# Reworking the delta (softplus) prologue: absolute value taken straight from PSUM on ScalarE, with the B/C projection and prologue steps reordered on three engines

A Trainium2 kernel in raw Bass, reviewed for correctness before it was run.

## The reference

~~~python
import numpy as np
import jax
import jax.numpy as jnp
def _softmax(x, axis=-1):
    return jax.nn.softmax(x, axis=axis)
def _gelu(x):
    return jax.nn.gelu(x, approximate=True)
def _silu(x):
    return jax.nn.silu(x)
def _sigmoid(x):
    return jax.nn.sigmoid(x)
def _layernorm(x, axis=-1, eps=1e-05):
    m = jnp.mean(x, axis=axis, keepdims=True)
    v = jnp.var(x, axis=axis, keepdims=True)
    return (x - m) / jnp.sqrt(v + eps)
def _scatter_add(tgt, idx, src, axis=0):
    return tgt.at[idx].add(src)
def _segment_sum(src, seg, n):
    return jax.ops.segment_sum(src, seg, n)
kernel_name = 'mk_seq_postln_d1_jaxref_r8_ddb7d6'
def setup_inputs(seed: int=0):
    np.random.seed(seed)
    _w = jnp.asarray
    def _L0_attn_setup():
        import jax, jax.numpy as jnp
        import numpy as np
        EPS = 1e-06
        N_HEADS = 4
        N_KV = 2
        def rmsnorm(x, w):
            xf = x.astype(jnp.float32)
            n = jax.lax.rsqrt(jnp.mean(jnp.square(xf), axis=-1, keepdims=True) + EPS)
            return (xf * n).astype(x.dtype) * w
        def selective_scan(x, delta, A, Bp, Cp, D_skip):
            Bb, L, D = x.shape
            N = A.shape[1]
            def step(h, inp):
                x_t, d_t, B_t, C_t = inp
                dA = jnp.exp(d_t[:, :, None] * A)
                h = dA * h + d_t[:, :, None] * B_t[:, None, :] * x_t[:, :, None]
                y_t = jnp.sum(h * C_t[:, None, :], axis=-1)
                return (h, y_t)
            h0 = jnp.zeros((Bb, D, N), x.dtype)
            xs = (x.transpose(1, 0, 2), delta.transpose(1, 0, 2), Bp.transpose(1, 0, 2), Cp.transpose(1, 0, 2))
            _, ys = jax.lax.scan(step, h0, xs)
            return ys.transpose(1, 0, 2) + x * D_skip
        def mamba_block(x, norm_m_w, in_proj_w, conv_w, conv_b, x_proj_w, dt_w, dt_b, A_log, D_skip, out_proj_w):
            d_inner = conv_w.shape[0]
            d_conv = conv_w.shape[-1]
            d_state = (x_proj_w.shape[0] - 1) // 2
            residual = x
            xn = rmsnorm(x, norm_m_w)
            xz = xn @ in_proj_w.T
            x_ssm, z = jnp.split(xz, 2, axis=-1)
            xc = x_ssm.transpose(0, 2, 1)
            xc = jax.lax.conv_general_dilated(xc, conv_w, window_strides=(1,), padding=[(d_conv - 1, 0)], feature_group_count=d_inner, dimension_numbers=('NCH', 'OIH', 'NCH')) + conv_b[None, :, None]
            x_ssm = jax.nn.silu(xc.transpose(0, 2, 1))
            ssm_p = x_ssm @ x_proj_w.T
            Bp = ssm_p[..., :d_state]
            Cp = ssm_p[..., d_state:2 * d_state]
            dt_raw = ssm_p[..., -1:]
            delta = jax.nn.softplus(dt_raw @ dt_w.T + dt_b)
            A = -jnp.exp(A_log)
            y = selective_scan(x_ssm, delta, A, Bp, Cp, D_skip)
            y = y * jax.nn.silu(z)
            return residual + y @ out_proj_w.T
        def attention_block(x, norm_attn_w, q_w, k_w, v_w, o_w, norm_ffn_w, gate_w, up_w, down_w):
            B, L, D = x.shape
            head_dim = D // N_HEADS
            scale = head_dim ** (-0.5)
            residual = x
            xn = rmsnorm(x, norm_attn_w)
            q = (xn @ q_w.T).reshape(B, L, N_HEADS, head_dim).transpose(0, 2, 1, 3)
            k = (xn @ k_w.T).reshape(B, L, N_KV, head_dim).transpose(0, 2, 1, 3)
            v = (xn @ v_w.T).reshape(B, L, N_KV, head_dim).transpose(0, 2, 1, 3)
            hpg = N_HEADS // N_KV
            k = jnp.repeat(k, hpg, axis=1)
            v = jnp.repeat(v, hpg, axis=1)
            attn = jnp.einsum('bhqd,bhkd->bhqk', q, k) * scale
            causal = jnp.triu(jnp.ones((L, L), dtype=bool), k=1)
            attn = jnp.where(causal[None, None], -jnp.inf, attn)
            attn = jax.nn.softmax(attn, axis=-1)
            out = jnp.einsum('bhqk,bhkd->bhqd', attn, v)
            out = out.transpose(0, 2, 1, 3).reshape(B, L, D) @ o_w.T
            x = residual + out
            residual = x
            xn = rmsnorm(x, norm_ffn_w)
            x_ffn = jax.nn.silu(xn @ gate_w.T) * (xn @ up_w.T) @ down_w.T
            return residual + x_ffn
        key = jax.random.key(seed)
        ks = jax.random.split(key, 16)
        d_model, d_state, d_conv, expand = (128, 16, 4, 2)
        d_inner = d_model * expand
        head_dim = d_model // N_HEADS
        ffn_h = int(d_model * 2.667)
        B, L = (4, 256)
        s = 0.02
        def rn(k, shape):
            return jax.random.normal(k, shape, jnp.float32) * s
        return {'x': jax.random.normal(ks[0], (B, L, d_model), jnp.float32), 'norm_m_w': jnp.ones(d_model, jnp.float32), 'in_proj_w': rn(ks[1], (d_inner * 2, d_model)), 'conv_w': rn(ks[2], (d_inner, 1, d_conv)), 'conv_b': jnp.zeros(d_inner, jnp.float32), 'x_proj_w': rn(ks[3], (d_state * 2 + 1, d_inner)), 'dt_w': rn(ks[4], (d_inner, 1)), 'dt_b': jnp.zeros(d_inner, jnp.float32), 'A_log': jnp.log(jnp.broadcast_to(jnp.arange(1, d_state + 1, dtype=jnp.float32), (d_inner, d_state))), 'D_skip': jnp.ones(d_inner, jnp.float32), 'out_proj_w': rn(ks[5], (d_model, d_inner)), 'norm_attn_w': jnp.ones(d_model, jnp.float32), 'q_w': rn(ks[6], (d_model, d_model)), 'k_w': rn(ks[7], (head_dim * N_KV, d_model)), 'v_w': rn(ks[8], (head_dim * N_KV, d_model)), 'o_w': rn(ks[9], (d_model, d_model)), 'norm_ffn_w': jnp.ones(d_model, jnp.float32), 'gate_w': rn(ks[10], (ffn_h, d_model)), 'up_w': rn(ks[11], (ffn_h, d_model)), 'down_w': rn(ks[12], (d_model, ffn_h))}
    _L0_attn_in = _L0_attn_setup()
    def _L0_ffn_setup():
        import jax, jax.numpy as jnp
        import numpy as np
        N_EMBD = 128
        N_STATE = 512
        key = jax.random.key(seed)
        k_x, k_w1, k_b1, k_w2, k_b2 = jax.random.split(key, 5)
        x = jax.random.normal(k_x, (4, 256, N_EMBD), dtype=jnp.float32)
        w1 = jax.random.normal(k_w1, (N_EMBD, N_STATE), dtype=jnp.float32) * (1.0 / np.sqrt(N_EMBD))
        b1 = jax.random.normal(k_b1, (N_STATE,), dtype=jnp.float32) * 0.02
        w2 = jax.random.normal(k_w2, (N_STATE, N_EMBD), dtype=jnp.float32) * (1.0 / np.sqrt(N_STATE))
        b2 = jax.random.normal(k_b2, (N_EMBD,), dtype=jnp.float32) * 0.02
        return {'x': x, 'w1': w1, 'b1': b1, 'w2': w2, 'b2': b2}
    _L0_ffn_in = _L0_ffn_setup()
    _d = {'L0_attn_x': _L0_attn_in['x'], 'L0_attn_norm_m_w': _L0_attn_in['norm_m_w'], 'L0_attn_in_proj_w': _L0_attn_in['in_proj_w'], 'L0_attn_conv_w': _L0_attn_in['conv_w'], 'L0_attn_conv_b': _L0_attn_in['conv_b'], 'L0_attn_x_proj_w': _L0_attn_in['x_proj_w'], 'L0_attn_dt_w': _L0_attn_in['dt_w'], 'L0_attn_dt_b': _L0_attn_in['dt_b'], 'L0_attn_A_log': _L0_attn_in['A_log'], 'L0_attn_D_skip': _L0_attn_in['D_skip'], 'L0_attn_out_proj_w': _L0_attn_in['out_proj_w'], 'L0_attn_norm_attn_w': _L0_attn_in['norm_attn_w'], 'L0_attn_q_w': _L0_attn_in['q_w'], 'L0_attn_k_w': _L0_attn_in['k_w'], 'L0_attn_v_w': _L0_attn_in['v_w'], 'L0_attn_o_w': _L0_attn_in['o_w'], 'L0_attn_norm_ffn_w': _L0_attn_in['norm_ffn_w'], 'L0_attn_gate_w': _L0_attn_in['gate_w'], 'L0_attn_up_w': _L0_attn_in['up_w'], 'L0_attn_down_w': _L0_attn_in['down_w'], 'L0_ffn_w1': _L0_ffn_in['w1'], 'L0_ffn_b1': _L0_ffn_in['b1'], 'L0_ffn_w2': _L0_ffn_in['w2'], 'L0_ffn_b2': _L0_ffn_in['b2']}
    _x0 = _d['L0_attn_x']
    _d['L0_attn_x'] = jax.random.normal(jax.random.fold_in(jax.random.key(seed), 1), (2, 1024, 128), dtype=_x0.dtype)
    del _x0
    return _d
def reference(L0_attn_x, L0_attn_norm_m_w, L0_attn_in_proj_w, L0_attn_conv_w, L0_attn_conv_b, L0_attn_x_proj_w, L0_attn_dt_w, L0_attn_dt_b, L0_attn_A_log, L0_attn_D_skip, L0_attn_out_proj_w, L0_attn_norm_attn_w, L0_attn_q_w, L0_attn_k_w, L0_attn_v_w, L0_attn_o_w, L0_attn_norm_ffn_w, L0_attn_gate_w, L0_attn_up_w, L0_attn_down_w, L0_ffn_w1, L0_ffn_b1, L0_ffn_w2, L0_ffn_b2):
    def _L0_attn_ref(x, norm_m_w, in_proj_w, conv_w, conv_b, x_proj_w, dt_w, dt_b, A_log, D_skip, out_proj_w, norm_attn_w, q_w, k_w, v_w, o_w, norm_ffn_w, gate_w, up_w, down_w):
        import jax, jax.numpy as jnp
        import numpy as np
        EPS = 1e-06
        N_HEADS = 4
        N_KV = 2
        def rmsnorm(x, w):
            xf = x.astype(jnp.float32)
            n = jax.lax.rsqrt(jnp.mean(jnp.square(xf), axis=-1, keepdims=True) + EPS)
            return (xf * n).astype(x.dtype) * w
        def selective_scan(x, delta, A, Bp, Cp, D_skip):
            Bb, L, D = x.shape
            N = A.shape[1]
            def step(h, inp):
                x_t, d_t, B_t, C_t = inp
                dA = jnp.exp(d_t[:, :, None] * A)
                h = dA * h + d_t[:, :, None] * B_t[:, None, :] * x_t[:, :, None]
                y_t = jnp.sum(h * C_t[:, None, :], axis=-1)
                return (h, y_t)
            h0 = jnp.zeros((Bb, D, N), x.dtype)
            xs = (x.transpose(1, 0, 2), delta.transpose(1, 0, 2), Bp.transpose(1, 0, 2), Cp.transpose(1, 0, 2))
            _, ys = jax.lax.scan(step, h0, xs)
            return ys.transpose(1, 0, 2) + x * D_skip
        def mamba_block(x, norm_m_w, in_proj_w, conv_w, conv_b, x_proj_w, dt_w, dt_b, A_log, D_skip, out_proj_w):
            d_inner = conv_w.shape[0]
            d_conv = conv_w.shape[-1]
            d_state = (x_proj_w.shape[0] - 1) // 2
            residual = x
            xn = rmsnorm(x, norm_m_w)
            xz = xn @ in_proj_w.T
            x_ssm, z = jnp.split(xz, 2, axis=-1)
            xc = x_ssm.transpose(0, 2, 1)
            xc = jax.lax.conv_general_dilated(xc, conv_w, window_strides=(1,), padding=[(d_conv - 1, 0)], feature_group_count=d_inner, dimension_numbers=('NCH', 'OIH', 'NCH')) + conv_b[None, :, None]
            x_ssm = jax.nn.silu(xc.transpose(0, 2, 1))
            ssm_p = x_ssm @ x_proj_w.T
            Bp = ssm_p[..., :d_state]
            Cp = ssm_p[..., d_state:2 * d_state]
            dt_raw = ssm_p[..., -1:]
            delta = jax.nn.softplus(dt_raw @ dt_w.T + dt_b)
            A = -jnp.exp(A_log)
            y = selective_scan(x_ssm, delta, A, Bp, Cp, D_skip)
            y = y * jax.nn.silu(z)
            return residual + y @ out_proj_w.T
        def attention_block(x, norm_attn_w, q_w, k_w, v_w, o_w, norm_ffn_w, gate_w, up_w, down_w):
            B, L, D = x.shape
            head_dim = D // N_HEADS
            scale = head_dim ** (-0.5)
            residual = x
            xn = rmsnorm(x, norm_attn_w)
            q = (xn @ q_w.T).reshape(B, L, N_HEADS, head_dim).transpose(0, 2, 1, 3)
            k = (xn @ k_w.T).reshape(B, L, N_KV, head_dim).transpose(0, 2, 1, 3)
            v = (xn @ v_w.T).reshape(B, L, N_KV, head_dim).transpose(0, 2, 1, 3)
            hpg = N_HEADS // N_KV
            k = jnp.repeat(k, hpg, axis=1)
            v = jnp.repeat(v, hpg, axis=1)
            attn = jnp.einsum('bhqd,bhkd->bhqk', q, k) * scale
            causal = jnp.triu(jnp.ones((L, L), dtype=bool), k=1)
            attn = jnp.where(causal[None, None], -jnp.inf, attn)
            attn = jax.nn.softmax(attn, axis=-1)
            out = jnp.einsum('bhqk,bhkd->bhqd', attn, v)
            out = out.transpose(0, 2, 1, 3).reshape(B, L, D) @ o_w.T
            x = residual + out
            residual = x
            xn = rmsnorm(x, norm_ffn_w)
            x_ffn = jax.nn.silu(xn @ gate_w.T) * (xn @ up_w.T) @ down_w.T
            return residual + x_ffn
        h = mamba_block(x, norm_m_w, in_proj_w, conv_w, conv_b, x_proj_w, dt_w, dt_b, A_log, D_skip, out_proj_w)
        return attention_block(h, norm_attn_w, q_w, k_w, v_w, o_w, norm_ffn_w, gate_w, up_w, down_w)
    def _L0_ffn_ref(x, w1, b1, w2, b2):
        import jax, jax.numpy as jnp
        import numpy as np
        N_EMBD = 128
        N_STATE = 512
        h = jax.nn.gelu(jnp.einsum('bse,eh->bsh', x, w1) + b1, approximate=False)
        return jnp.einsum('bsh,he->bse', h, w2) + b2
    x = L0_attn_x
    x = _layernorm(x + _L0_attn_ref(x, L0_attn_norm_m_w, L0_attn_in_proj_w, L0_attn_conv_w, L0_attn_conv_b, L0_attn_x_proj_w, L0_attn_dt_w, L0_attn_dt_b, L0_attn_A_log, L0_attn_D_skip, L0_attn_out_proj_w, L0_attn_norm_attn_w, L0_attn_q_w, L0_attn_k_w, L0_attn_v_w, L0_attn_o_w, L0_attn_norm_ffn_w, L0_attn_gate_w, L0_attn_up_w, L0_attn_down_w), axis=-1)
    x = _layernorm(x + _L0_ffn_ref(x, L0_ffn_w1, L0_ffn_b1, L0_ffn_w2, L0_ffn_b2), axis=-1)
    return x
_drawn_inputs = setup_inputs
def setup_inputs(seed=0):
    import zlib
    import numpy as np
    out = dict(_drawn_inputs(seed))
    spreads = {'L0_attn_norm_m_w': (1.0, 0.6),
     'L0_attn_conv_b': (0.0, 0.8),
     'L0_attn_dt_b': (0.0, 0.8),
     'L0_attn_D_skip': (1.0, 0.6),
     'L0_attn_norm_attn_w': (1.0, 0.6),
     'L0_attn_norm_ffn_w': (1.0, 0.6)}
    factors = {'L0_attn_in_proj_w': 8.0,
     'L0_attn_conv_w': 8.0,
     'L0_attn_x_proj_w': 8.0,
     'L0_attn_dt_w': 8.0,
     'L0_attn_A_log': 8.0,
     'L0_attn_out_proj_w': 8.0,
     'L0_attn_q_w': 8.0,
     'L0_attn_k_w': 8.0,
     'L0_attn_v_w': 8.0,
     'L0_attn_o_w': 8.0,
     'L0_attn_gate_w': 8.0,
     'L0_attn_up_w': 8.0,
     'L0_attn_down_w': 8.0,
     'L0_ffn_b1': 5.123,
     'L0_ffn_b2': 3.319}
    for name, (base, spread) in spreads.items():
        noise = np.random.default_rng([zlib.crc32(name.encode()), seed]).standard_normal(out[name].shape)
        drawn = base * np.exp(spread * noise) if base else spread * noise
        out[name] = jnp.asarray(drawn.astype(out[name].dtype))
    for name, factor in factors.items():
        out[name] = (out[name] * factor).astype(out[name].dtype)
    return out
~~~

## The kernel before

This version passed the check below.

Parts that the change does not touch are left out, as marked.

~~~python
import concourse.bass as bass
from concourse import mybir
from contextlib import ExitStack
BATCH, SEQ, D = 2, 1024, 128
DI, NSTATE, DCONV = 256, 16, 4
HEADS, KV, HD = 4, 2, 32
FFN, MLP = 341, 512
CT = 512
NC = SEQ // CT
NH = DI // 128
NS, DS = 4, 32
NG, DG = NSTATE // NS, DI // DS
QT = SEQ // 128
FM = [128, 128, FFN - 256]
MM = MLP // 128
EPS_RMS, EPS_LN = 1e-6, 1e-5
W_COLS = {"in": 512, "xp": 2 * 33, "nm": 1, "na": 1, "nf": 1, "cb": 2, "taps": DCONV, "dtw": 2, "dtb": 2, "dsk": 2,
          "b1": 4, "alog": 32, "out": 256, "q": 128, "k": 64, "v": 64, "o": 128, "gate": FFN,
          "up": FFN, "down": 384, "w1": 512, "w2": 512}
C_COLS = {"ident": 128, "center": 128, "mean": 128, "selD": 4 * 128, "sum": 32, "mask": 128, "ones": 128,
          "less1": 1, "less2": 1}
def offsets(cols):
# ... lines 23 to 27 left out
W_AT, W_ALL = offsets(W_COLS)
C_AT, C_ALL = offsets(C_COLS)
W_FIRST = W_AT["out"][0]
SIGNALS = {
    "a_ready": 1, "nega_ready": 1, "square_ready": 8, "meansq_ready": 8, "log_ready": 8, "rstd_ready": 8, "xn_ready": 2,
    "inproj_ready": 8, "tap_ready": 2 * DCONV, "tanh_ready": 8, "gated_ready": 8,
    "dtraw_ready": 2, "bcraw_ready": 2, "bc1_ready": 2, "bcrest_ready": 2, "bc2_ready": 2, "bcparts_ready": 2,
    "dtpre_ready": 4, "abs_ready": 2, "expabs_ready": 2, "log1p_ready": 2,
    "u_ready": 2, "resid_ready": 2, "relulog_ready": 2, "delta_ready": 2, "du0_ready": 1, "du1_ready": 1,
    "brep_ready": 4, "crep_ready": 4, "brep_stored": 4, "crep0_stored": 2, "crep1_stored": 2,
# ... lines 38 to 52 left out
def build(nc, x, wts, cst, convw, b2, out):
    fp32, bf16 = mybir.dt.float32, mybir.dt.bfloat16
    ALU, ACT, AX = mybir.AluOpType, mybir.ActivationFunctionType, mybir.AxisListType
    LN_EXP = "natural_log_exp_and_others"
    ctx = ExitStack()
    with ctx:
        def sb(name, shape, dt=fp32):
            return ctx.enter_context(nc.sbuf_tensor(name, shape, dt))
        def sem(name):
            return ctx.enter_context(nc.semaphore(name))
        w_sb = sb("w_sb", [128, W_ALL])
        c_sb = sb("c_sb", [128, C_ALL])
        def W(name, a=0, b=None):
            at, n = W_AT[name]
            return w_sb[:, at + a:at + (n if b is None else b)]
        def C(name):
            at, n = C_AT[name]
# ... lines 70 to 72 left out
        wconv_sb = sb("wconv_sb", [128, DCONV, 128])
        wbc_sb = sb("wbc_sb", [128, NH, 3, 32])
        wdt_sb = sb("wdt_sb", [128, NH, 128])
        wout_sb = sb("wout_sb", [128, NH, D])
        wq_sb = sb("wq_sb", [128, D])
        wk_sb = sb("wk_sb", [128, HEADS, HD])
# ... lines 79 to 83 left out
        nega_sb = sb("nega_sb", [128, DG * NG])
        cbh_sb = sb("cbh_sb", [128, NH])
        dskh_sb = sb("dskh_sb", [128, NH])
        identb = sb("identb", [128, 128], bf16)
        maskb = sb("maskb", [128, 128], bf16)
# ... lines 89 to 91 left out
        xn_sb = sb("xn_sb", [128, DCONV - 1 + SEQ])
        xs_sb = sb("xs_sb", [128, NC, NH, CT])
        zs_sb = sb("zs_sb", [128, NC, NH, CT])
        bc_sb = sb("bc_sb", [128, NC, CT], bf16)
        selbc_sb = sb("selbc_sb", [128, 32, 32], bf16)
        dt_sb = sb("dt_sb", [128, NC, NH, CT])
        e_sb = sb("e_sb", [128, NC, NH, CT])
        l_sb = sb("l_sb", [128, NC, NH, CT])
        delta_sb = sb("delta_sb", [128, NC, NH, CT])
        du_sb = sb("du_sb", [128, NC, NH, CT])
        brep_sb = sb("brep_sb", [128, NC, NG, CT])
        crep_sb = sb("crep_sb", [128, NC, NG, CT])
        NDEC, NDRV, NST, NHC = 6, 4, 12, 4
# ... lines 105 to 107 left out
        hc_sb = sb("hc_sb", [128, NHC, CT])
        y_sb = dt_sb
        convw_sb = decay_sb[:, 0:2, :].rearrange("p a t -> p (a t)").rearrange("p (j d) -> p j d", j=DCONV)
        v_sb, th_sb = drive_sb, state_sb[:, 0:4, :]
# ... lines 112 to 117 left out
        xn2_sb = e_sb[:, 0, :, :].rearrange("p a t -> p (a t)")
        attn_sb = l_sb[:, 1, :, :].rearrange("p a t -> p (a t)")
        vt_sb = sb("vt_sb", [128, QT, KV * HD])
        crep_b = crep_sb[:, :, :, :].rearrange("p c g t -> p (c g t)").bitcast(bf16)
# ... lines 122 to 126 left out
        Q_PARTS = [(0, 0, 1), (1, 0, 2)]
        K_PARTS = [(0, 1, 0), (1, 2, 0)]
# ... lines 129 to 145 left out
        ps = ctx.enter_context(nc.psum_tensor("ps", [128, 8 * CT], fp32))
        def bank(k, a=0, b=CT, rows=slice(0, 128)):
            return ps[rows, k * CT + a:k * CT + b]
        DU_BANK = [2, 6]
        XPROJ_BANK = [4, 6]
        B_BANK, C_BANK = [2, 0, 6, 6], [4, 4, 6, 6]
        IN_BANK = [0, 1, 3, 2, 0, 5, 5, 5]
        X_ORDER = [1, 0, 3, 2]
        SILU_ORDER = [0, 1, 3, 2]
        def banks(k, n, rows=slice(0, 128)):
            return ps[rows, k * CT:(k + n) * CT].rearrange("p (w t) -> p w t", w=n)
        OPROJ_BANK = [7, 6]
        ROW_BANK = [4, 0]
        MEANSQ = [4, 5, 4, 2, 7, 7, 6, 7, 1, 0]
# ... lines 160 to 167 left out
        S = {name: sem(name) for name in SIGNALS}
# ... lines 169 to 177 left out
        N_SETUP_DVE = 3
# ... lines 179 to 197 left out
        def _(pool):
# ... lines 199 to 202 left out
            nc.gpsimd.tensor_scalar(wbc_sb[:, :, :, :],
                                    W("xp").rearrange("p (h n) -> p h n", h=NH)[:, :, 0:32]
                                    .rearrange("p h (a n) -> p h a n", a=1).to_broadcast([128, NH, 3, 32]),
                                    0.5, 1.0, ALU.mult, ALU.mult)
            for h in range(NH):
                nc.gpsimd.tensor_scalar(wdt_sb[:, h, :], W("xp", 33 * h + 32, 33 * h + 33).to_broadcast([128, 128]),
                                        0.5, 1.0, ALU.mult, ALU.mult)
            nc.gpsimd.tensor_scalar(dskh_sb[:, :], W("dsk"), 0.5, 1.0, ALU.mult, ALU.mult)
            pool.wait_ge(consts_loaded, 16)
            for n, scale in ((0, 0.5), (1, 1.0)):
                last = nc.gpsimd.tensor_scalar(selbc_sb[:, 16 * n:16 * n + 16, :],
                                               C("sum")[:, 16 * n:16 * n + 16].rearrange("p (n a) -> p n a", a=1)
                                               .to_broadcast([128, 16, 32]), scale, 1.0, ALU.mult, ALU.mult)
            last.then_inc(setup_pool, 1)
            pool.wait_ge(rest_loaded, 16)
# ... lines 218 to 258 left out
        def _(act):
# ... lines 260 to 262 left out
            def rstd(count, k, eps):
                act.wait_ge(S["meansq_ready"], count("meansq_ready", k + 1))
                nc.scalar.activation(log_sb[:, k % 2, :], bank(MEANSQ[k]), ACT.Ln,
                                     bias=eps_sb[:, eps:eps + 1]).then_inc(S["log_ready"], 1)
                act.wait_ge(S["log_ready"], count("log_ready", k + 1))
                nc.scalar.activation(rstd_sb[:, k % 2, :], log_sb[:, k % 2, :], ACT.Exp,
                                     scale=-0.5).then_inc(S["rstd_ready"], 1)
            def first_squares(x_loads, k):
                act.wait_ge(x_loaded, x_loads)
                for c in range(NC):
                    squares(x_sb[:, c * CT:(c + 1) * CT], k + c)
            act.preload_act_table_set(LN_EXP)
            first_squares(16, 0)
            for c in range(NC):
                rstd(turns(0), c, 0)
            with act.Fori(0, BATCH) as b:
                count = turns(b)
                act.wait_ge(loaded, 32)
                nc.scalar.activation(a_sb[:, :], W("alog"), ACT.Exp).then_inc(S["a_ready"], 1)
                act.preload_act_table_set("exp_and_others")
                act.wait_ge(setup_dve, N_SETUP_DVE)
                def tanh_x(n):
                    u = SILU_ORDER[n]
                    if u % 2:
                        act.wait_ge(S["tap_ready"], count("tap_ready", DCONV * (u // 2 + 1)))
                        nc.scalar.activation(th_sb[:, u, :], v_sb[:, u, :], ACT.Tanh,
                                             scale=0.5).then_inc(S["tanh_ready"], 1)
                    else:
                        act.wait_ge(S["inproj_ready"], count("inproj_ready", u + 2))
                        nc.scalar.activation(v_sb[:, u, :], bank(IN_BANK[u]), ACT.Identity, bias=W("cb", 0, 1))
                        nc.scalar.activation(th_sb[:, u, :], bank(IN_BANK[u]), ACT.Tanh, scale=0.5,
                                             bias=cbh_sb[:, 0:1]).then_inc(S["tanh_ready"], 1)
                def tanh_z(u):
                    act.wait_ge(S["inproj_ready"], count("inproj_ready", u + 1))
                    nc.scalar.activation(zs_sb[:, u // 2 - 2, u % 2, :], bank(IN_BANK[u]), ACT.Tanh,
                                         scale=0.5).then_inc(S["tanh_ready"], 1)
                def bc_part1(c):
                    act.wait_ge(S["bcraw_ready"], count("bcraw_ready", c + 1))
                    nc.scalar.activation(bc1_sb[0:96, c, :], bank(XPROJ_BANK[c], rows=slice(0, 96)),
                                         ACT.Copy).then_inc(S["bc1_ready"], 1)
                def bc_part2(c):
                    act.wait_ge(S["bcrest_ready"], count("bcrest_ready", c + 1))
                    nc.scalar.activation(bc2_sb[0:96, c, :], bcrest_sb[0:96, c, :],
                                         ACT.Copy).then_inc(S["bc2_ready"], 1)
                def abs_exp(c, between=None):
                    act.wait_ge(S["dtpre_ready"], count("dtpre_ready", 2 * c + 2))
                    nc.scalar.activation(l_sb[:, c, :, :], dt_sb[:, c, :, :], ACT.Abs).then_inc(S["abs_ready"], 1)
                    if between:
                        between(c)
                    act.wait_ge(S["abs_ready"], count("abs_ready", c + 1))
                    nc.scalar.activation(e_sb[:, c, :, :], l_sb[:, c, :, :], ACT.Exp,
                                         scale=-1.0).then_inc(S["expabs_ready"], 1)
                def log1p(c):
                    act.wait_ge(S["expabs_ready"], count("expabs_ready", c + 1))
                    nc.scalar.activation(l_sb[:, c, :, :], e_sb[:, c, :, :], ACT.Ln,
                                         bias=C("ones")[:, 0:1]).then_inc(S["log1p_ready"], 1)
                def store_b(k):
                    c, g = k // 2, 2 * (k % 2)
                    act.wait_ge(S["brep_ready"], count("brep_ready", k + 1))
                    nc.scalar.activation(brep_sb[:, c, g:g + 2, :], banks(B_BANK[k], 2),
                                         ACT.Copy).then_inc(S["brep_stored"], 1)
                def store_c1(k):
                    act.wait_ge(S["crep_ready"], count("crep_ready", k + 1))
                    nc.scalar.activation(crep_sb[:, 1, 2 * (k % 2):2 * (k % 2) + 2, :], banks(C_BANK[k], 2),
                                         ACT.Copy).then_inc(S["crep1_stored"], 1)
                for n in range(2):
                    tanh_x(n)
                act.wait_ge(consts_loaded, 16)
                abs_exp(0)
                tanh_x(2)
                tanh_x(3)
                tanh_z(4)
                act.preload_act_table_set(LN_EXP)
                bc_part1(0)
                log1p(0)
                bc_part2(0)
                store_b(0)
                store_b(1)
                abs_exp(1, bc_part1)
                bc_part2(1)
                log1p(1)
                act.preload_act_table_set("exp_and_others")
                act.wait_ge(out_free, 16 * NC * b + 16)
                act.wait_ge(S["nega_ready"], count("nega_ready", 1))
                for i in range(64):
                    pr, c, ng, s = scan_tile(i)
                    if ng == 0:
                        act.wait_ge(S["drep_ready"], count("drep_ready", i // 8 + 1))
                    if i >= NDEC:
                        act.wait_ge(S["state_ready"], count("state_ready", i - NDEC + 1))
                    col = (2 * pr + s) * NG + ng
                    nc.scalar.activation(decay_sb[:, i % NDEC, :], bank(s), ACT.Exp,
                                         scale=nega_sb[:, col:col + 1]).then_inc(S["decay_ready"], 1)
                    if i == 1:
                        store_b(2)
                        tanh_z(5)
                    if i == 3:
                        store_c1(2)
                        store_b(3)
                    if i == 5:
                        store_c1(3)
                    if i == 9:
                        tanh_z(6)
                    if i == 16:
                        tanh_z(7)
                        act.preload_act_table_set(LN_EXP)
                def part1(c):
                    act.wait_ge(S["qk_ready"], count("qk_ready", c + 1))
                    nc.scalar.activation(part_sb[0][:, :, c * CT:(c + 1) * CT], banks(2 * c, 2),
                                         ACT.Copy).then_inc(S["part1_ready"], 1)
                def part2(c):
                    act.wait_ge(S["rest1_ready"], count("rest1_ready", c + 1))
                    nc.scalar.activation(part_sb[1][:, :, c * CT:(c + 1) * CT], rest_sb[:, c, :, :],
                                         ACT.Copy).then_inc(S["part2_ready"], 1)
# ... lines 377 to 408 left out
                def inverse_sum(c):
# ... lines 410 to 415 left out
                    nc.scalar.activation(rden_sb[:, c, :], log_sb[:, c, :], ACT.Exp,
                                         scale=-1.0).then_inc(S["rden_ready"], 1)
                max_rows(0)
                for v in range(16):
# ... lines 420 to 432 left out
                def gate_tanh(u):
# ... lines 434 to 437 left out
                    nc.scalar.activation(th_sb[rows, u % 4, :], bank(2 * (u % 3), rows=rows), ACT.Tanh,
                                         scale=0.5).then_inc(S["gtanh_ready"], 1)
                act.preload_act_table_set("exp_and_others")
                gate_tanh(0)
# ... lines 442 to 454 left out
                for u in range(8):
# ... lines 456 to 459 left out
                    nc.scalar.activation(gelu_sb[:, u // MM, m, :], bank(2 + u % 4), ACT.Gelu,
                                         bias=W("b1", m, m + 1)).then_inc(S["gelu_ready"], 1)
                act.preload_act_table_set(LN_EXP)
                for c in range(NC):
                    rstd(count, 8 + c, 0)
                for c in range(NC):
                    tiles = slice(4 * c, 4 * c + 4)
                    act.wait_ge(S["meanvar_ready"], count("meanvar_ready", 4 * c + 4))
                    nc.scalar.activation(lv_sb[:, tiles], mv_sb[:, tiles, 1], ACT.Ln,
                                         bias=eps_sb[:, 1:2]).then_inc(S["logvar_ready"], 1)
                    act.wait_ge(S["logvar_ready"], count("logvar_ready", c + 1))
                    nc.scalar.activation(rs2_sb[:, tiles], lv_sb[:, tiles], ACT.Exp,
                                         scale=-0.5).then_inc(S["rstd2_ready"], 1)
        @block.vector
        def _(dve):
# ... lines 475 to 477 left out
            dve.wait_ge(loaded, 32)
            nc.vector.tensor_scalar(win_sb[:, :], W("in"), W("nm"), None, ALU.mult).then_inc(setup_dve, 1)
            nc.vector.tensor_scalar(cbh_sb[:, :], W("cb"), 0.5, None, ALU.mult).then_inc(setup_dve, 1)
            dve.wait_ge(setup_dve, 2)
            for j in range(DCONV):
# ... lines 483 to 490 left out
                                            x_sb[:, c * CT:(c + 1) * CT], rstd_sb[:, c, :],
                                            ALU.mult).then_inc(S["xn_ready"], 1)
            first_norm(turns(0), 16, 0)
            with dve.Fori(0, BATCH) as b:
                count = turns(b)
                dve.wait_ge(setup_pool, 2)
                def convolve(c, taps):
                    for j in taps:
                        back = DCONV - 1 - j
                        lo = back if c == 0 else 0
                        v = v_sb[:, 2 * c + 1, lo:CT]
                        at = IN_BANK[2 * c + 1] * CT
                        raw = ps[:, at + lo - back:at + CT - back]
                        if back == 0:
                            dve.wait_ge(S["inproj_ready"], count("inproj_ready", 2 * c + 1))
                            nc.vector.tensor_scalar(v, raw, W("taps", j, j + 1), W("cb", 1, 2), ALU.mult,
                                                    ALU.add).then_inc(S["tap_ready"], 1)
                        else:
                            dve.wait_ge(S["tap_ready"], count("tap_ready", DCONV * c + back))
                            nc.vector.scalar_tensor_tensor(out=v, in0=raw, scalar=W("taps", j, j + 1), in1=v,
                                                           op0=ALU.mult, op1=ALU.add).then_inc(S["tap_ready"], 1)
                def gate_x(n):
                    u = SILU_ORDER[n]
                    dve.wait_ge(S["tanh_ready"], count("tanh_ready", n + 1))
                    nc.vector.scalar_tensor_tensor(out=xs_sb[:, u // 2, u % 2, :], in0=th_sb[:, u, :], scalar=1.0,
                                                   in1=v_sb[:, u, :], op0=ALU.add,
                                                   op1=ALU.mult).then_inc(S["gated_ready"], 1)
                def gate_z(u):
                    dve.wait_ge(S["tanh_ready"], count("tanh_ready", u + 1))
                    zs = zs_sb[:, u // 2 - 2, u % 2, :]
                    nc.vector.scalar_tensor_tensor(out=zs, in0=zs, scalar=1.0, in1=bank(IN_BANK[u]), op0=ALU.add,
                                                   op1=ALU.mult).then_inc(S["gated_ready"], 1)
                def dt(c):
                    dve.wait_ge(S["dtraw_ready"], count("dtraw_ready", c + 1))
                    for h in range(NH):
                        nc.vector.tensor_scalar(dt_sb[:, c, h, :], bank(XPROJ_BANK[c] + 1), W("dtw", h, h + 1),
                                                W("dtb", h, h + 1), ALU.mult, ALU.add).then_inc(S["dtpre_ready"], 1)
                def bc_rest(c):
                    dve.wait_ge(S["bc1_ready"], count("bc1_ready", c + 1))
                    nc.vector.scalar_tensor_tensor(out=bcrest_sb[0:96, c, :], in0=bc1_sb[0:96, c, :],
                                                   scalar=C("less1")[0:96, :],
                                                   in1=bank(XPROJ_BANK[c], rows=slice(0, 96)), op0=ALU.mult,
                                                   op1=ALU.add).then_inc(S["bcrest_ready"], 1)
                def bc_parts(c):
                    dve.wait_ge(S["bc2_ready"], count("bc2_ready", c + 1))
                    nc.vector.scalar_tensor_tensor(out=bc_sb[0:96, c, :], in0=bc2_sb[0:96, c, :],
                                                   scalar=C("less2")[0:96, :], in1=bcrest_sb[0:96, c, :],
                                                   op0=ALU.mult, op1=ALU.add).then_inc(S["bcparts_ready"], 1)
                def store_c0(k):
                    dve.wait_ge(S["crep_ready"], count("crep_ready", k + 1))
                    nc.vector.tensor_copy(crep_sb[:, 0, 2 * k:2 * k + 2, :],
                                          banks(C_BANK[k], 2)).then_inc(S["crep0_stored"], 1)
                def round_u(c):
                    dve.wait_ge(S["expabs_ready"], count("expabs_ready", c + 1))
                    nc.vector.tensor_scalar(u_sb[:, c, :, :], e_sb[:, c, :, :], 1.0, None,
                                            ALU.add).then_inc(S["u_ready"], 1)
                def residue(c):
                    dve.wait_ge(S["u_ready"], count("u_ready", c + 1))
                    nc.vector.scalar_tensor_tensor(out=u_sb[:, c, :, :], in0=u_sb[:, c, :, :], scalar=-1.0,
                                                   in1=e_sb[:, c, :, :], op0=ALU.add,
                                                   op1=ALU.subtract).then_inc(S["resid_ready"], 1)
                def relu_log(c):
                    dve.wait_ge(S["log1p_ready"], count("log1p_ready", c + 1))
                    nc.vector.scalar_tensor_tensor(out=delta_sb[:, c, :, :], in0=dt_sb[:, c, :, :], scalar=0.0,
                                                   in1=l_sb[:, c, :, :], op0=ALU.max,
                                                   op1=ALU.add).then_inc(S["relulog_ready"], 1)
                def delta(c):
                    dve.wait_ge(S["relulog_ready"], count("relulog_ready", c + 1))
                    nc.vector.tensor_tensor(delta_sb[:, c, :, :], delta_sb[:, c, :, :], u_sb[:, c, :, :],
                                            ALU.subtract).then_inc(S["delta_ready"], 1)
                dve.wait_ge(S["a_ready"], count("a_ready", 1))
                nc.vector.tensor_scalar(nega_sb[:, :], a_sb[:, :], -1.0, None, ALU.mult).then_inc(S["nega_ready"], 1)
                convolve(0, (3, 2, 1, 0))
                gate_x(0)
                gate_x(1)
                convolve(1, (3, 2))
                dt(0)
                convolve(1, (1, 0))
                round_u(0)
                gate_x(2)
                gate_x(3)
                residue(0)
                gate_z(4)
                bc_rest(0)
                relu_log(0)
                bc_parts(0)
                delta(0)
                dt(1)
                dve.wait_ge(S["delta_ready"], count("delta_ready", 1))
                nc.vector.tensor_tensor(du_sb[:, 0, :, :], delta_sb[:, 0, :, :], xs_sb[:, 0, :, :],
                                        ALU.mult).then_inc(S["du0_ready"], 1)
                store_c0(0)
                bc_rest(1)
                store_c0(1)
                round_u(1)
                bc_parts(1)
                residue(1)
                def drive(k):
                    _, c, ng, _ = scan_tile(2 * k)
                    if ng == 0:
                        dve.wait_ge(S["durep_ready"], count("durep_ready", k // 4 + 1))
                    if k in (0, 4):
                        dve.wait_ge(S["brep_stored"], count("brep_stored", 2 * c + 2))
                    if k >= 2:
                        dve.wait_ge(S["state_ready"], count("state_ready", 2 * k - 2))
                    slot = 2 * k % NDRV
                    nc.vector.tensor_tensor(drive_sb[:, slot:slot + 2, :], banks(DU_BANK[k // 4 % 2], 2),
                                            twice(brep_sb[:, c, ng, :]), ALU.mult).then_inc(S["drive_ready"], 1)
                def finish_y(k):
                    h, c = k // NC, k % NC
                    dve.wait_ge(S["hc_summed"], count("hc_summed", 32 * h + 8 * c + 24))
                    nc.vector.scalar_tensor_tensor(out=y_sb[:, c, h, :], in0=xs_sb[:, c, h, :],
                                                   scalar=dskh_sb[:, h:h + 1], in1=bank(4 + c), op0=ALU.mult,
                                                   op1=ALU.add).then_inc(S["yskip_ready"], 1)
                    dve.wait_ge(S["yskip_ready"], count("yskip_ready", k + 1))
                    nc.vector.tensor_tensor(y_sb[:, c, h, :], y_sb[:, c, h, :], zs_sb[:, c, h, :],
                                            ALU.mult).then_inc(S["y_ready"], 1)
                def add_mamba(c):
                    dve.wait_ge(S["outproj_ready"], count("outproj_ready", c + 1))
                    nc.vector.tensor_tensor(h1_sb[:, c * CT:(c + 1) * CT], x_sb[:, c * CT:(c + 1) * CT], bank(2 + c),
                                            ALU.add).then_inc(S["h1_ready"], 1)
                drive(0)
                for i in range(64):
                    _, c, _, _ = scan_tile(i)
                    if i % 2 == 0 and i + 2 < 64:
                        drive(i // 2 + 1)
                    dve.wait_ge(S["decay_ready"], count("decay_ready", i + 1))
                    if i % 2 == 0:
                        dve.wait_ge(S["drive_ready"], count("drive_ready", i // 2 + 1))
                    if i >= NST and i % 2 == 0:
                        dve.wait_ge(S["hc_ready"], count("hc_ready", (i - NST) // 2 + 1))
                    first = 0.0
                    if c:
                        dve.wait_ge(S["state_ready"], count("state_ready", i - 7))
                        first = state_sb[:, (i - 8) % NST, CT - 1:CT]
                    nc.vector.tensor_tensor_scan(state_sb[:, i % NST, :], decay_sb[:, i % NDEC, :],
                                                 drive_sb[:, i % NDRV, :], first,
                                                 ALU.mult, ALU.add).then_inc(S["state_ready"], 1)
                    if i == 0:
                        relu_log(1)
                    if i == 1:
                        delta(1)
                    if i in (2, 9, 14):
                        gate_z(5 + (2, 9, 14).index(i))
                    if i in (29, 37, 59):
                        finish_y((29, 37, 59).index(i))
                    if i == 61:
                        add_mamba(0)
                def attention_norm(c):
                    dve.wait_ge(S["rstd_ready"], count("rstd_ready", 2 + c + 1))
                    nc.vector.tensor_tensor(xn2_sb[:, c * CT:(c + 1) * CT], h1_sb[:, c * CT:(c + 1) * CT],
                                            rstd_sb[:, c, :], ALU.mult).then_inc(S["xn2_ready"], 1)
                def rest(c):
                    dve.wait_ge(S["part1_ready"], count("part1_ready", c + 1))
                    nc.vector.tensor_tensor(rest_sb[:, c, :, :], banks(2 * c, 2),
                                            part_sb[0][:, :, c * CT:(c + 1) * CT],
                                            ALU.subtract).then_inc(S["rest1_ready"], 1)
                def store_stack(u):
                    dve.wait_ge(S["stack_ready"], count("stack_ready", u + 1))
                    nc.vector.tensor_copy(stack_target(u), banks(4 + 2 * (u % 2), 2, rows=slice(0, 96))
                                          ).then_inc(S["stack_b_stored"], 1)
                attention_norm(0)
                finish_y(3)
                nc.vector.memset(qstack[96:128, 0, :, :], 0.0).then_inc(S["pad_ready"], 1)
                rest(0)
                add_mamba(1)
                store_stack(1)
                attention_norm(1)
                def max_parts(c):
                    m = negmax_sb[:, 16 * c:16 * c + 16]
                    dve.wait_ge(S["max_ready"], count("max_ready", 16 * c + 16))
                    nc.vector.tensor_copy(maxpart_sb[:, c, :, 0], m).then_inc(S["maxpart_ready"], 1)
                    dve.wait_ge(S["maxpart_ready"], count("maxpart_ready", 2 * c + 1))
# ... lines 664 to 674 left out
                for n in range(QT * HEADS):
                    K = (n // HEADS + 1) * 128
# ... lines 677 to 765 left out
        def _(pe):
# ... lines 767 to 774 left out
            with pe.Fori(0, BATCH) as b:
# ... lines 776 to 795 left out
                def x_proj_dt(c):
                    pe.wait_ge(S["gated_ready"], count("gated_ready", 2 * c + 2))
                    for h in range(NH):
                        last = mm(bank(XPROJ_BANK[c] + 1), wdt_sb[:, h, :], xs_sb[:, c, h, :], start=(h == 0),
                                  stop=(h == NH - 1))
                    last.then_inc(S["dtraw_ready"], 1)
                def x_proj_bc(c):
                    for h in range(NH):
                        last = mm(bank(XPROJ_BANK[c], rows=slice(0, 96)),
                                  wbc_sb[:, h, :, :].rearrange("p a n -> p (a n)"), xs_sb[:, c, h, :],
                                  start=(h == 0), stop=(h == NH - 1))
                    last.then_inc(S["bcraw_ready"], 1)
                def spread_b(k):
                    c = k // 2
                    if k == 0:
                        pe.wait_ge(S["gated_ready"], count("gated_ready", 5))
                    if k == 3:
                        pe.wait_ge(S["crep1_stored"], count("crep1_stored", 1))
                    if k % 2 == 0:
                        pe.wait_ge(S["bcparts_ready"], count("bcparts_ready", c + 1))
                    for w in range(2):
                        n = 4 * (2 * (k % 2) + w)
                        last = mm(bank(B_BANK[k] + w), selbc_sb[0:96, n:n + 4, :].rearrange("p n r -> p (n r)"),
                                  bc_sb[0:96, c, :], start=True, stop=True)
                    last.then_inc(S["brep_ready"], 1)
                def spread_c(k):
                    c = k // 2
                    if k == 0:
                        pe.wait_ge(S["dtpre_ready"], count("dtpre_ready", 2))
                    if k == 1:
                        pe.wait_ge(S["crep0_stored"], count("crep0_stored", 1))
                    if k >= 2:
                        pe.wait_ge(S["brep_stored"], count("brep_stored", k + 1))
                    for w in range(2):
                        n = 16 + 4 * (2 * (k % 2) + w)
                        last = mm(bank(C_BANK[k] + w), selbc_sb[0:96, n:n + 4, :].rearrange("p n r -> p (n r)"),
                                  bc_sb[0:96, c, :], start=True, stop=True)
                    last.then_inc(S["crep_ready"], 1)
                for n in range(3):
                    in_proj(X_ORDER[n])
                pe.wait_ge(setup_pool, 2)
                x_proj_dt(0)
                in_proj(X_ORDER[3])
                in_proj(4)
                x_proj_bc(0)
                x_proj_dt(1)
                spread_b(0)
                spread_b(1)
                spread_c(0)
                x_proj_bc(1)
                def spread(q, k, src, ready):
                    pr, c, _, _ = scan_tile(8 * q)
                    for s in range(2):
                        h, j = (2 * pr + s) // 4, (2 * pr + s) % 4
                        last = mm(bank(k + s), C("selD")[:, 128 * j:128 * j + 128], src[:, c, h, :], start=True,
                                  stop=True)
                    last.then_inc(S[ready], 1)
                def out_proj(c):
                    if c == 0:
                        pe.wait_ge(setup_pool, 3)
                        pe.wait_ge(S["drive_ready"], count("drive_ready", 28))
                    pe.wait_ge(S["y_ready"], count("y_ready", NC + c + 1))
                    for h in range(NH):
                        last = mm(bank(2 + c), wout_sb[:, h, :], y_sb[:, c, h, :], start=(h == 0), stop=(h == NH - 1))
                    last.then_inc(S["outproj_ready"], 1)
                def qk(c):
                    if c == 0:
                        pe.wait_ge(S["decay_ready"], count("decay_ready", 64))
                    pe.wait_ge(S["xn2_ready"], count("xn2_ready", c + 1))
                    xn2 = xn2_sb[:, c * CT:(c + 1) * CT]
                    mm(bank(2 * c), wq_sb[:, :], xn2, start=True, stop=True)
                    mm(bank(2 * c + 1), wk_sb[:, :, :].rearrange("p a n -> p (a n)"), xn2, start=True,
                       stop=True).then_inc(S["qk_ready"], 1)
                def values():
                    pe.wait_ge(S["stack_a_stored"], count("stack_a_stored", 8))
                    for t in range(QT):
                        last = mm(bank(4, 64 * t, 64 * t + 64), xn2_sb[:, t * 128:(t + 1) * 128], wv_sb[:, :],
                                  start=True, stop=True)
                    last.then_inc(S["v_ready"], 1)
                pe.wait_ge(S["delta_ready"], count("delta_ready", 1))
                pe.wait_ge(S["brep_stored"], count("brep_stored", 2))
                spread(0, 0, delta_sb, "drep_ready")
                pe.wait_ge(S["du0_ready"], count("du0_ready", 1))
                spread(0, DU_BANK[0], du_sb, "durep_ready")
                spread_c(1)
                pe.wait_ge(S["dtpre_ready"], count("dtpre_ready", 4))
                spread_b(2)
                in_proj(5)
# ... lines 884 to 920 left out
                def scores(n):
                    i, h = n // HEADS, n % HEADS
                    K = (i + 1) * 128
# ... lines 924 to 1111 left out
def kernel(**inputs):
# ... lines 1113 to 1121 left out
    parts = {
# ... lines 1123 to 1125 left out
        "w1": f["ffn_w1"], "w2": halves(f["ffn_w2"], 4),
        "nm": f["attn_norm_m_w"][:, None], "na": f["attn_norm_attn_w"][:, None], "nf": f["attn_norm_ffn_w"][:, None],
        "cb": f["attn_conv_b"].reshape(2, 128).T, "taps": f["attn_conv_w"][128:, 0, :], "dtw": f["attn_dt_w"].reshape(2, 128).T,
        "dtb": f["attn_dt_b"].reshape(2, 128).T, "dsk": f["attn_D_skip"].reshape(2, 128).T,
        "b1": f["ffn_b1"].reshape(4, 128).T, "alog": alog,
    }
    wts = np.ascontiguousarray(np.concatenate([parts[k] for k in W_COLS], axis=1))
    p, q = np.arange(128)[:, None], np.arange(128)[None, :]
    eye = (p == q).astype(np.float32)
    consts = {
        "ident": eye, "center": eye - np.float32(1 / 128), "mean": np.full((128, 128), 1 / 128, np.float32),
        "selD": np.concatenate([(p % 32 == q % 32) & (p // 32 == j) for j in range(4)], axis=1),
        "sum": (p % 32 == np.arange(32)[None, :]).astype(np.float32),
        "mask": np.where(q > p, np.float32(-1e30), np.float32(0)),
        "ones": np.ones((128, 128), np.float32),
# ... lines 1141 to 1148 left out
    args = [nc.dram_tensor(n, a.shape, mybir.dt.float32, kind="ExternalInput").ap() for n, a in arrays.items()]
    out = nc.dram_tensor("out", (128, BATCH * QT, D), mybir.dt.float32, kind="ExternalOutput").ap()
# ... lines 1151 to 1154 left out
~~~

## The change

The change shortens the chain from the dt projection to the softplus. ScalarE now computes |dt| directly from the projection's PSUM bank, with `dtw` as scale and `dtb` as bias, so it no longer waits for VectorE to write `dt_sb`. VectorE computes `dt_sb` later, after ScalarE has left the bank. The second chunk's B/C projection, its softplus and the copies of the replicated B and C are reordered on TensorE, ScalarE and VectorE, so that the scan can start sooner.

~~~diff
--- before.py
+++ after.py
@@ -303,13 +303,14 @@
                 def bc_part2(c):
                     act.wait_ge(S["bcrest_ready"], count("bcrest_ready", c + 1))
                     nc.scalar.activation(bc2_sb[0:96, c, :], bcrest_sb[0:96, c, :],
                                          ACT.Copy).then_inc(S["bc2_ready"], 1)
-                def abs_exp(c, between=None):
-                    act.wait_ge(S["dtpre_ready"], count("dtpre_ready", 2 * c + 2))
-                    nc.scalar.activation(l_sb[:, c, :, :], dt_sb[:, c, :, :], ACT.Abs).then_inc(S["abs_ready"], 1)
-                    if between:
-                        between(c)
+                def abs_exp(c):
+                    act.wait_ge(S["dtraw_ready"], count("dtraw_ready", c + 1))
+                    for h in range(NH):
+                        last = nc.scalar.activation(l_sb[:, c, h, :], bank(XPROJ_BANK[c] + 1), ACT.Abs,
+                                                    scale=W("dtw", h, h + 1), bias=W("dtb", h, h + 1))
+                    last.then_inc(S["abs_ready"], 1)
                     act.wait_ge(S["abs_ready"], count("abs_ready", c + 1))
                     nc.scalar.activation(e_sb[:, c, :, :], l_sb[:, c, :, :], ACT.Exp,
                                          scale=-1.0).then_inc(S["expabs_ready"], 1)
                 def log1p(c):
@@ -335,13 +336,14 @@
                 act.preload_act_table_set(LN_EXP)
                 bc_part1(0)
                 log1p(0)
                 bc_part2(0)
+                abs_exp(1)
+                bc_part1(1)
+                log1p(1)
                 store_b(0)
                 store_b(1)
-                abs_exp(1, bc_part1)
                 bc_part2(1)
-                log1p(1)
                 act.preload_act_table_set("exp_and_others")
                 act.wait_ge(out_free, 16 * NC * b + 16)
                 act.wait_ge(S["nega_ready"], count("nega_ready", 1))
                 for i in range(64):
@@ -520,9 +522,9 @@
                     zs = zs_sb[:, u // 2 - 2, u % 2, :]
                     nc.vector.scalar_tensor_tensor(out=zs, in0=zs, scalar=1.0, in1=bank(IN_BANK[u]), op0=ALU.add,
                                                    op1=ALU.mult).then_inc(S["gated_ready"], 1)
                 def dt(c):
-                    dve.wait_ge(S["dtraw_ready"], count("dtraw_ready", c + 1))
+                    dve.wait_ge(S["abs_ready"], count("abs_ready", c + 1))
                     for h in range(NH):
                         nc.vector.tensor_scalar(dt_sb[:, c, h, :], bank(XPROJ_BANK[c] + 1), W("dtw", h, h + 1),
                                                 W("dtb", h, h + 1), ALU.mult, ALU.add).then_inc(S["dtpre_ready"], 1)
                 def bc_rest(c):
@@ -562,30 +564,28 @@
                 nc.vector.tensor_scalar(nega_sb[:, :], a_sb[:, :], -1.0, None, ALU.mult).then_inc(S["nega_ready"], 1)
                 convolve(0, (3, 2, 1, 0))
                 gate_x(0)
                 gate_x(1)
-                convolve(1, (3, 2))
-                dt(0)
-                convolve(1, (1, 0))
+                convolve(1, (3, 2, 1, 0))
                 round_u(0)
                 gate_x(2)
                 gate_x(3)
-                residue(0)
+                dt(0)
                 gate_z(4)
                 bc_rest(0)
+                residue(0)
                 relu_log(0)
                 bc_parts(0)
                 delta(0)
-                dt(1)
                 dve.wait_ge(S["delta_ready"], count("delta_ready", 1))
                 nc.vector.tensor_tensor(du_sb[:, 0, :, :], delta_sb[:, 0, :, :], xs_sb[:, 0, :, :],
                                         ALU.mult).then_inc(S["du0_ready"], 1)
+                bc_rest(1)
                 store_c0(0)
-                bc_rest(1)
-                store_c0(1)
+                dt(1)
                 round_u(1)
+                residue(1)
                 bc_parts(1)
-                residue(1)
                 def drive(k):
                     _, c, ng, _ = scan_tile(2 * k)
                     if ng == 0:
                         dve.wait_ge(S["durep_ready"], count("durep_ready", k // 4 + 1))
@@ -626,8 +626,9 @@
                     nc.vector.tensor_tensor_scan(state_sb[:, i % NST, :], decay_sb[:, i % NDEC, :],
                                                  drive_sb[:, i % NDRV, :], first,
                                                  ALU.mult, ALU.add).then_inc(S["state_ready"], 1)
                     if i == 0:
+                        store_c0(1)
                         relu_log(1)
                     if i == 1:
                         delta(1)
                     if i in (2, 9, 14):
@@ -838,12 +839,12 @@
                 in_proj(X_ORDER[3])
                 in_proj(4)
                 x_proj_bc(0)
                 x_proj_dt(1)
+                x_proj_bc(1)
                 spread_b(0)
                 spread_b(1)
                 spread_c(0)
-                x_proj_bc(1)
                 def spread(q, k, src, ready):
                     pr, c, _, _ = scan_tile(8 * q)
                     for s in range(2):
                         h, j = (2 * pr + s) // 4, (2 * pr + s) % 4
~~~

## The check

The check is the build for the chip, then a run in the instruction-level simulator with its race detector on. The run must end, and the outputs must be finite and agree with the reference within bounds. The ways it can end:

A. it passes
B. a data race: two accesses to the same memory (SBUF, PSUM or DRAM) that nothing orders, a PSUM bank conflict among them
C. a semaphore race: a wait that different increments can meet, or an increment or clear that is not ordered with a wait and can change what the wait sees
D. deadlock or hang: instructions wait on each other for ever, whether the build finds the cycle, the simulator stops, or the run times out
E. NaN or inf turns up in an output or on the way
F. wrong values: finite, but they differ from the reference by more than the check allows
G. a read of memory that was never written or still holds another tile's data, or an access out of bounds
H. the build refuses the kernel: no space, an operand or instruction that the hardware rules do not allow, or a check of the builder such as low-precision accumulation
I. the chip stops the program with an error

## The review, before the run

**PSUM banks**
- Banks 5 and 7 (dt projection): TensorE writes, `abs_exp(c)` waits `dtraw_ready` c+1, and `dt(c)` waits `abs_ready` c+1. The two readers never overlap. `spread_c(0)` reuses bank 5 after `dtpre_ready` 2, and `spread_b(2)` reuses bank 7 after `dtpre_ready` 4. Safe.
- Bank 6: `x_proj_bc(1)` moves ahead of `spread_b(0)`. It still follows `x_proj_dt(1)`, which waits `gated_ready` 4. That wait puts all of the previous trip's ScalarE and VectorE work behind it. `spread_b(2)` waits `bcparts_ready` 2, after both readers. Safe.
- Banks 4 and 5 under `store_c0(1)`: this copy now runs after scan 0 and after `bc_parts(1)`. Previously `bcparts_ready` 2, or any `state_ready`, implied it was finished; now neither `bcparts_ready` 2 nor `state_ready` 1 does. `in_proj(5)` writes bank 5 and the y sums write bank 4 after it, so `in_proj(5)` needs an explicit `crep0_stored` 2. Those lines are not shown. `spread_c(1)` does wait on `crep0_stored` explicitly, so the guard probably exists.

**Deadlock**
- ScalarE `bc_part1(1)` needs `bcraw_ready` 2, which TensorE now issues before `spread_b(0)`.
- VectorE `bc_rest(1)` needs `bc1_ready` 2. ScalarE reaches it after `bc_part2(0)`, which needs only `bc_rest(0)`.
- `store_b(0)` needs `bcparts_ready` 1, which does not depend on chunk 1's B/C projection or its softplus.
- `dt(1)` follows `store_c0(0)`, which needs `crep_ready` 1, and that needs `dtpre_ready` 2 and, behind `spread_b(0)`, `gated_ready` 5 and `bcparts_ready` 1.
- `store_c0(1)` after scan 0 needs `crep_ready` 2, and `spread_c(1)` needs `crep0_stored` 1 and, before it on TensorE, `delta_ready` 1, `brep_stored` 2 and `du0_ready` 1. No cycle.

**Counts**
- `abs_ready` still gets one increment per chunk, on the second half. In-order completion covers the first half. `dtpre_ready` still totals 4.

**Numerics and operands**
- Per-partition scale and bias are legal for this `Abs` activation. `Abs` already ran under both table sets. A fused multiply-add in place of two roundings is negligible inside exp(-|dt|).

**`dt_sb`: least trusted**
`relu_log(c)` reads `dt_sb[:, c]`, which VectorE wrote in `dt(c)`. It waits only for `log1p_ready` c+1. Before the change that was enough, because dt → `dtpre_ready` → Abs → Exp → Ln → `log1p_ready` formed a chain. Now Abs reads PSUM, so `log1p_ready` says nothing about `dt_sb`.

Chunk 0 on VectorE runs `round_u(0)`, `gate_x(2)`, `gate_x(3)`, `dt(0)`, `gate_z(4)`, `bc_rest(0)`, `residue(0)`, `relu_log(0)`. The waits after `dt(0)` are:
- `tanh_ready` 5: ScalarE `tanh_z(4)`, behind `inproj_ready` 5.
- `bc1_ready` 1: ScalarE, behind `bcraw_ready` 1. TensorE's visible waits up to there reach only `gated_ready` 2.
- `u_ready` 1: incremented by `round_u(0)`, which precedes `dt(0)`.
- `log1p_ready` 1: ScalarE, behind `dtraw_ready` 1.

No visible path leads back to `dt(0)` or anything after it. The first wait that would cover it is `bc2_ready` 1 in `bc_parts(0)`, one instruction too late. The write and the read are therefore ordered only by the VectorE queue.

The Trainium skill's VectorE page (VectorE: DVE Perf Modes) says the pipeline drain does not make a same-engine read-after-write safe, and that a semaphore does. It also says one intervening VectorE instruction removed the staleness it measured, and three stand here, so silicon may give right values. The kernel, however, waits on every other such dependency shown, for example through `tap_ready`, `u_ready`, `relulog_ready`, `delta_ready`, `yskip_ready`. A detector built on semaphores should report this pair.

Chunk 1 is covered: `dt(1)` precedes `round_u(1)`, and `residue(1)` waits `u_ready` 2. A `dtpre_ready` 2c+2 wait in `relu_log` would close the gap.

**Aliases**
`y_sb` is `dt_sb`, and `attn_sb` lies in `l_sb`. Their previous-trip readers on TensorE finish before `dtraw_ready`. Safe.

Chances: A 22, B 70, C 1, D 2, E 1, F 2, G 1, H 1, I 0.

Forecast: B

## The result

The version failed with a data race.

~~~text
RaceCondition: Single-core race (core 0)
READ(dt_sb) without proper synchronization with prior op WRITE(dt_sb) which is DVE instruction #25, but this READ is only synchronized with DVE instructions through #22.
Prior Instruction I-1176 : DVE TensorScalarPtr wait:S[abs_ready]>=R[DVE_tmp_1165] out=[dt.float32@dt_sb_set:[[2048, 128], [1, 512]]] in=[dt.float32@ps_set+2560:[[4096, 128], [1, 512]], dt.float32@w_sb_set+587:[[3359, 128], [1, 1]], dt.float32@w_sb_set+589:[[3359, 128], [1, 1]]] op0=AluOpType.mult reverse0=False op1=AluOpType.add reverse1=False apply_transpose=False is_tensor_scalar_addr=False is_scalar_tensor_tensor=False is_tensor_tensor_scan=False negate_second_output=False  update:S[dtpre_ready]++1
Current Instruction I-1185 : DVE TensorScalarPtr wait:S[log1p_ready]>=R[DVE_tmp_1165] out=[dt.float32@delta_sb_set:[[2048, 128], [1, 1024]]] in=[dt.float32@dt_sb_set:[[2048, 128], [1, 1024]], 0, dt.float32@l_sb_set:[[2048, 128], [1, 1024]]] op0=AluOpType.max reverse0=False op1=AluOpType.add reverse1=False apply_transpose=False is_tensor_scalar_addr=False is_scalar_tensor_tensor=True is_tensor_tensor_scan=False negate_second_output=False  update:S[relulog_ready]++1
~~~

## The repair

A later version passed the same check. Against the failing version:

~~~diff
--- before.py
+++ after.py
@@ -546,18 +546,19 @@
                     dve.wait_ge(S["expabs_ready"], count("expabs_ready", c + 1))
                     nc.vector.tensor_scalar(u_sb[:, c, :, :], e_sb[:, c, :, :], 1.0, None,
                                             ALU.add).then_inc(S["u_ready"], 1)
                 def residue(c):
                     dve.wait_ge(S["u_ready"], count("u_ready", c + 1))
                     nc.vector.scalar_tensor_tensor(out=u_sb[:, c, :, :], in0=u_sb[:, c, :, :], scalar=-1.0,
                                                    in1=e_sb[:, c, :, :], op0=ALU.add,
                                                    op1=ALU.subtract).then_inc(S["resid_ready"], 1)
                 def relu_log(c):
+                    dve.wait_ge(S["dtpre_ready"], count("dtpre_ready", 2 * c + 2))
                     dve.wait_ge(S["log1p_ready"], count("log1p_ready", c + 1))
                     nc.vector.scalar_tensor_tensor(out=delta_sb[:, c, :, :], in0=dt_sb[:, c, :, :], scalar=0.0,
                                                    in1=l_sb[:, c, :, :], op0=ALU.max,
                                                    op1=ALU.add).then_inc(S["relulog_ready"], 1)
                 def delta(c):
                     dve.wait_ge(S["relulog_ready"], count("relulog_ready", c + 1))
                     nc.vector.tensor_tensor(delta_sb[:, c, :, :], delta_sb[:, c, :, :], u_sb[:, c, :, :],
                                             ALU.subtract).then_inc(S["delta_ready"], 1)
                 dve.wait_ge(S["a_ready"], count("a_ready", 1))
~~~

## Why

The fault is a dependency the change removed without replacing. `relu_log(c)` reads `dt_sb[:, c, :, :]`, which VectorE itself writes in `dt(c)`. Its only wait is `dve.wait_ge(S["log1p_ready"], count("log1p_ready", c + 1))`.

Before the change that wait was enough. `dt(c)` raised `dtpre_ready`, and `abs_exp` waited for `dtpre_ready` 2c+2 because its Abs read `dt_sb`. Exp and Ln followed through `abs_ready` and `expabs_ready`, so `log1p_ready` reached c+1 only after both halves of `dt(c)` had landed.

After the change Abs reads `bank(XPROJ_BANK[c] + 1)` and waits for `dtraw_ready`, which TensorE raises. The log chain no longer passes through `dt_sb`. `dt(c)` now waits for `abs_ready`, so it follows Abs and runs beside the rest of the chain.

The message fits chunk 0.
- The write goes to `dt_sb_set` at offset 0 over 512 columns, from `ps_set+2560`. Since 2560 is 5 × 512, that is bank 5, `XPROJ_BANK[0] + 1`.
- The scalars at 587 and 589 are the first columns of `dtw` and `dtb`. So this is `dt(0)` with h = 0, instruction #25.
- The read covers 1024 columns at offset 0, waits on `log1p_ready` and updates `relulog_ready`. That is `relu_log(0)`.

The number 22 can be counted back. VectorE runs `round_u(0)`, `gate_x(2)`, `gate_x(3)`, then `dt(0)`. If h = 0 of `dt(0)` is #25, then `gate_x(3)` is #24, `gate_x(2)` is #23 and `round_u(0)` is #22. The latest VectorE instruction that any wait before the read reaches back to is therefore `round_u(0)`, through `dve.wait_ge(S["u_ready"], count("u_ready", c + 1))` in `residue(0)`.

The other waits in between, `tanh_ready` in `gate_z(4)`, `bc1_ready` in `bc_rest(0)` and `log1p_ready`, add nothing later. `bc_parts(0)` waits for `bc2_ready`, which does lie behind `bc_rest(0)` and so behind `dt(0)`, but it comes after `relu_log(0)`.

The repair is one line in `relu_log`: `dve.wait_ge(S["dtpre_ready"], count("dtpre_ready", 2 * c + 2))`. The two writes of `dt(0)` raise that semaphore twice on completion. `dt(1)` is issued later than `relu_log(0)`, so a value of 2 can come only from `dt(0)`. This is a real ordering of write before read, not a silencing of the checker. It cannot deadlock, because the increments come from earlier instructions in the same queue.

For chunk 1 the new wait looks redundant: `dt(1)` precedes `round_u(1)`, and `residue(1)` waits for `u_ready` 2, which precedes `relu_log(1)`. The detector's own wording, "synchronized with DVE instructions through #22", counts a wait on a later instruction as covering earlier ones.

The repair changes nothing else, and the repaired version passed the same check. So the reordering of `x_proj_bc(1)`, `store_b`, `store_c0(1)`, `bc_rest(1)` and `abs_exp(1)`, and the new PSUM read in `abs_exp`, raised no fault of their own in that check. One report is shown for the failing run. It does not show whether a detector that went on would also have named h = 1 of `dt(0)`, though the code leaves that write equally uncovered.

## On a chip

The Trainium skill's page "VectorE: DVE Perf Modes" says the pipeline drain does not make a same-engine read-after-write safe. The same page reports that one intervening VectorE instruction removed the staleness it measured, and three instructions stand between the second write of `dt(0)` and the read, so wrong values are unlikely there. No chip run is shown.

## The review in hindsight

The forecast and the cause were right. The deciding step was to ask what `log1p_ready` still proved once Abs read PSUM: "Now Abs reads PSUM, so `log1p_ready` says nothing about `dt_sb`." The review then listed every VectorE wait between `dt(0)` and `relu_log(0)` and traced each to its source.

It placed the `u_ready` wait at `round_u(0)`, before `dt(0)`. The tool's "through #22" is that same instruction by count. It also separated chunk 1, where `residue(1)` supplies the cover, from chunk 0, where `residue(0)` does not, and it named the wait that the repair later added.

The doubt over banks 4 and 5 under `store_c0(1)` was left open because the guarding lines are not shown. The repaired version's pass closes it for the check. No real flaw stands out.

## What to carry to other kernels

When a consumer is switched to another source of the same data, look for every later reader that relied on the old chain for its ordering. A semaphore several steps downstream may have covered a buffer only because the first step read it and each later step waited for the one before.
Program order on VectorE does not replace a wait between a write and a later read. When instructions on one engine are reordered, list for each read the waits since the write and find the latest instruction each one proves complete, separately for each chunk.
